# A change to a kernel

A Trainium2 kernel in raw Bass. Each change is traced through the code before it is run; then its result is given, and at the end why.

## The inputs

From the reference program:

~~~python
kernel_name = 'mk_early_fusion_d1_tok_img1024_r4_79979d'
~~~

The reference program's inputs, by name, type and shape:

~~~text
x: float32 [16, 3, 96, 96]
txt: float32 [16, 77, 256]
L0_tok_W: float32 [768, 256]
L0_tok_b: float32 [256]
L0_tok_cls_token: float32 [1, 1, 256]
L0_tok_pos_embedding: float32 [1, 37, 256]
L0_tok_gamma: float32 [256]
L0_tok_beta: float32 [256]
L0_attn_W_dq: float32 [128, 256]
L0_attn_W_uq: float32 [256, 128]
L0_attn_W_dkv: float32 [128, 256]
L0_attn_W_uk: float32 [256, 128]
L0_attn_W_uv: float32 [256, 128]
L0_attn_W_o: float32 [256, 256]
L0_ffn_w_gate: float32 [1024, 256]
L0_ffn_w_up: float32 [1024, 256]
L0_ffn_w_down: float32 [256, 1024]
~~~

## The kernel

This version passes the check below. Parts that the changes do not touch are left out, as marked.

~~~python
from contextlib import ExitStack
import concourse.bass as bass
from concourse import mybir
F32 = mybir.dt.float32
BF16 = mybir.dt.bfloat16
ALU = mybir.AluOpType
ACT = mybir.ActivationFunctionType
AX_X = mybir.AxisListType.X
P = 128
BATCH = 16
PAIRS = BATCH // 2
PATCH = 16
SIDE = 6
NPATCH = SIDE * SIDE
IMG = NPATCH + 1
TXT = 77
T = IMG + TXT
E = 256
EK = E // P
PK = 3 * PATCH * PATCH // P
B_AT = 64
ROWS = B_AT + IMG
HEADS = 16
HS = E // HEADS
LAT = 128
BANKS = 4
HPB = HEADS // BANKS
PARTS = 3
COPIES = 8
SHIFT = P - T
INNER = 1024
IK = INNER // P
HALF = INNER // 2
EPS = 1e-5
TINY = 1e-5
QMAX = 127.0
MAGIC = 1.5 * 2.0 ** 23
NEG = -1e30
def fusion_kernel(nc, patches, txt, tok_w, tok_b, cls, pos, gamma, beta, w_dq, w_uqT, w_dkv, w_uk,
                  w_uv, w_oT, w_gateT, w_upT, w_downT, identity, masks, out):
    with ExitStack() as ctx:
        def sb(name, shape, dt=F32):
            return ctx.enter_context(nc.sbuf_tensor(name, shape, dt))
        def psum(name, shape):
            return ctx.enter_context(nc.psum_tensor(name, shape, F32))
        def sem(name):
            return ctx.enter_context(nc.semaphore(name))
# ... lines 48 to 66 left out
        wg_f = sb("wg_f", [P, EK * INNER])
        wu_f = sb("wu_f", [P, EK * INNER])
        wd_f = sb("wd_f", [P, IK * E])
        wg = sb("wg", [P, EK, INNER], BF16)
        wu = sb("wu", [P, EK, INNER], BF16)
        wd = sb("wd", [P, IK, E], BF16)
        ones = sb("ones", [P, P])
        eps_t = sb("eps_t", [P, 2])
        w_abs = sb("w_abs", [P, 4])
        w_mean = sb("w_mean", [P, 4])
        w_inv = sb("w_inv", [P, 4])
        w_fac = sb("w_fac", [P, 4])
# ... lines 79 to 122 left out
        U_ps = psum("U_ps", [P, 512])
# ... lines 124 to 135 left out
        ld_ffn = sem("ld_ffn")
# ... lines 137 to 148 left out
        wabs = sem("wabs")
        wsum = sem("wsum")
        wscale = sem("wscale")
        wstep = sem("wstep")
        wternary = sem("wternary")
        s_emb_ps = sem("s_emb_ps")
        s_emb = sem("s_emb")
# ... lines 156 to 168 left out
        s_xnT = sem("s_xnT")
        s_qk_ps = sem("s_qk_ps")
        s_parta = sem("s_parta")
        s_rest = sem("s_rest")
# ... lines 173 to 177 left out
        s_v = sem("s_v")
# ... lines 179 to 182 left out
        s_nmT = sem("s_nmT")
# ... lines 184 to 187 left out
        s_y = sem("s_y")
# ... lines 189 to 210 left out
        N_CONST, N_TOK, N_ROW, N_ATTN, N_FFN, N_TXT = 80, 16, 96, 96, 48, 48
        ZERO_ROWS = 2
        def hrow(i, x, a=0, b=T):
            return h[a:b, bass.ds(i * 2 + x, 1), :].rearrange("p o e -> p (o e)")
        block = ctx.enter_context(nc.Block())
        @block.sync
        def _(sp):
            sp.dma_start(pat[:], patches[0]).then_inc(ld_pat, 16)
            sp.dma_start(w_emb[:], tok_w.rearrange("(k p) e -> p k e", p=P)).then_inc(ld_tok, 16)
            sp.dma_start(ident[:], identity).then_inc(ld_const, 16)
            sp.dma_start(dq_sb[:], w_dq).then_inc(ld_attn, 16)
            sp.dma_start(uqT_sb[:], w_uqT).then_inc(ld_attn, 16)
            sp.dma_start(dkv_sb[:], w_dkv).then_inc(ld_attn, 16)
            sp.dma_start(uk_sb[:], w_uk.rearrange("(k p) e -> p k e", p=P)).then_inc(ld_attn, 16)
            sp.dma_start(uv_sb[:], w_uv.rearrange("(k p) e -> p k e", p=P)).then_inc(ld_attn, 16)
            sp.dma_start(oT_sb[:], w_oT.rearrange("(k p) e -> p k e", p=P)).then_inc(ld_attn, 16)
            sp.dma_start(wg_f[:].rearrange("p (k e) -> p k e", k=EK),
                         w_gateT.rearrange("(k p) e -> p k e", p=P)).then_inc(ld_ffn, 16)
            sp.dma_start(wu_f[:].rearrange("p (k e) -> p k e", k=EK),
                         w_upT.rearrange("(k p) e -> p k e", p=P)).then_inc(ld_ffn, 16)
            sp.dma_start(wd_f[:].rearrange("p (k e) -> p k e", k=IK),
                         w_downT.rearrange("(k p) e -> p k e", p=P)).then_inc(ld_ffn, 16)
            def load_patches(i):
                sp.wait_ge(s_emb_ps, i)
                sp.dma_start(pat[:], patches[bass.ds(i, 1)].rearrange("o p k r -> (o p) k r"))\
                    .then_inc(ld_pat, 16)
            def store(i):
                sp.wait_ge(s_res, i * 2 + 1)
                sp.dma_start(out[bass.ds(i * 2, 1)].rearrange("o t e -> (o t) e"), res[0:T, 0])\
                    .then_inc(stored, 16)
                sp.wait_ge(s_res, i * 2 + 2)
                o = out[bass.ds(i * 2 + 1, 1)].rearrange("o t e -> (o t) e")
                sp.dma_start(o[IMG:IMG + B_AT], res[0:B_AT, 1]).then_inc(stored, 16)
                sp.dma_start(o[0:IMG], res[B_AT:ROWS, 1]).then_inc(stored, 16)
                sp.dma_start(o[ROWS:T], res[ROWS:T, 1]).then_inc(stored, 16)
            load_patches(1)
            load_patches(2)
            with sp.Fori(1, PAIRS - 2) as i:
                load_patches(i + 2)
                store(i - 1)
            for i in range(PAIRS - 2, PAIRS + 1):
                store(i - 1)
            sp.wait_ge(stored, PAIRS * 64)
        @block.gpsimd
        def _(pool):
            pool.memset(tokbias[:], 0.0).then_inc(zero_rows, 1)
            pool.memset(posrow[:], 0.0).then_inc(zero_rows, 1)
            pool.memset(nhalf[:], -0.5).then_inc(set_pool, 1)
            pool.memset(ones[:], 1.0).then_inc(set_pool, 1)
            pool.memset(stT[:], 0.0).then_inc(set_pool, 1)
            pool.memset(vone[:], 1.0).then_inc(set_pool, 1)
            pool.memset(eps_t[:], EPS).then_inc(set_pool, 1)
            pool.wait_ge(set_pool, 5)
            def embed(i):
                pool.wait_ge(s_emv, i + 1)
                pool.tensor_tensor(e_ve[0:ROWS], e_mv[0:ROWS, 1:2], eps_t[0:ROWS, 0:1], ALU.add).then_inc(s_eve, 1)
                pool.wait_ge(s_eve, i + 1)
                pool.tensor_tensor(e_rs[0:ROWS], e_ve[0:ROWS], nhalf[0:ROWS, 0:1], ALU.pow).then_inc(s_ers, 1)
            def ln1(i):
                pool.wait_ge(s_amv, i * 2 + 2)
                pool.tensor_tensor(a_ve[0:T], a_mv[0:T, :, 1], eps_t[0:T], ALU.add).then_inc(s_ave, 1)
                pool.wait_ge(s_ave, i + 1)
                pool.tensor_tensor(a_rs[0:T], a_ve[0:T], nhalf[0:T], ALU.pow).then_inc(s_ars, 1)
            def part_c(i, x):
                n = i * 2 + x
                pool.wait_ge(s_partb, n * 2 + 2)
                r = rest[0:T, x].rearrange("p (s h o d) -> p s h o d", s=2, h=HEADS, o=1)
                pool.tensor_tensor(stk[0:T, x, 0, :, 6:8], r[:, 0].broadcast_to([T, HEADS, 2, HS]),
                                   stk[0:T, x, 0, :, 3:4].broadcast_to([T, HEADS, 2, HS]),
                                   ALU.subtract).then_inc(s_partc, 1)
                pool.tensor_tensor(stk[0:T, x, 1, :, 2:6:3], r[:, 1].broadcast_to([T, HEADS, 2, HS]),
                                   stk[0:T, x, 1, :, 1:2].broadcast_to([T, HEADS, 2, HS]),
                                   ALU.subtract).then_inc(s_partc, 1)
            def ln2(i, x):
                pool.wait_ge(s_fmv, i * 2 + x + 1)
                pool.tensor_tensor(f_ve[0:T], f_mv[0:T, 1:2], eps_t[0:T, 0:1], ALU.add).then_inc(s_fve, 1)
                pool.wait_ge(s_fve, i * 2 + x + 1)
                pool.tensor_tensor(f_rs[0:T], f_ve[0:T], nhalf[0:T, 0:1], ALU.pow).then_inc(s_frs, 1)
            def iteration(i):
                ln2(i - 1, 0)
                part_c(i, 0)
                part_c(i, 1)
                ln2(i - 1, 1)
                embed(i + 1)
                ln1(i + 1)
            embed(0)
            ln1(0)
            part_c(0, 0)
            part_c(0, 1)
            embed(1)
            ln1(1)
            with pool.Fori(1, PAIRS - 1) as i:
                iteration(i)
            ln2(PAIRS - 2, 0)
            part_c(PAIRS - 1, 0)
            part_c(PAIRS - 1, 1)
            ln2(PAIRS - 2, 1)
            ln2(PAIRS - 1, 0)
            ln2(PAIRS - 1, 1)
        @block.scalar
        def _(act):
            act.dma_start(ident_h[:], masks[:, 0:P]).then_inc(ld_const, 16)
            act.dma_start(picks[:], masks[:, P:P * (BANKS + 2)].rearrange("p (m t) -> p m t", t=P)).then_inc(ld_const, 16)
            m = masks[:, P * (BANKS + 2):].rearrange("p (x m t) -> p x m t", x=2, t=T)
            act.dma_start(mask_sb[:], m[:, :, 0]).then_inc(ld_const, 16)
            act.dma_start(maxmask[:], m[:, :, 1:]).then_inc(ld_const, 16)
            act.wait_ge(zero_rows, ZERO_ROWS)
# ... lines 318 to 330 left out
            act.activation(w_qkv[:, :, 0:E], G_ps[:].rearrange("p (k e) -> p k e", k=EK), ACT.Copy,
                           scale=HS ** -0.5).then_inc(wq_sb, 1)
            act.copy(wqT[:].rearrange("p k e -> p (k e)"), U_ps[:]).then_inc(wq_sb, 1)
            act.wait_ge(keff_ps, 1)
            act.copy(kv_eff[:], G_ps[:]).then_inc(keff_sb, 1)
            act.wait_ge(wkv_ps, 1)
            act.copy(w_qkv[:, 0, E:3 * E], U_ps[:]).then_inc(wkv_sb, 1)
            act.wait_ge(wkv_ps, 2)
            act.copy(w_qkv[:, 1, E:3 * E], G_ps[:]).then_inc(wkv_sb, 1)
            def evac_xnT(i):
                act.wait_ge(s_xnT_ps, i + 1)
                act.copy(xnT[:].rearrange("p k t -> p (k t)"), M0[:, 0:EK * 2 * T]).then_inc(s_xnT, 1)
            def part_a(i, x):
                act.wait_ge(s_qk_ps, i * 2 + x + 1)
                q = M1[0:T].rearrange("p (s h o d) -> p s h o d", s=2, h=HEADS, o=1)
                act.copy(stk[0:T, x, 0, :, 0:3], q[:, 0].broadcast_to([T, HEADS, 3, HS])).then_inc(s_parta, 1)
                act.copy(stk[0:T, x, 1, :, 0:7:3], q[:, 1].broadcast_to([T, HEADS, 3, HS])).then_inc(s_parta, 1)
            def part_b(i, x):
                act.wait_ge(s_rest, i * 2 + x + 1)
                r = rest[0:T, x].rearrange("p (s h o d) -> p s h o d", s=2, h=HEADS, o=1)
                act.copy(stk[0:T, x, 0, :, 3:6], r[:, 0].broadcast_to([T, HEADS, 3, HS])).then_inc(s_partb, 1)
                act.copy(stk[0:T, x, 1, :, 1:8:3], r[:, 1].broadcast_to([T, HEADS, 3, HS])).then_inc(s_partb, 1)
            def evac_stack(i, x):
                for n in range(4):
                    act.wait_ge(s_stk_ps, (i * 2 + x) * 4 + n + 1)
                    act.copy(stT[:, n % 2, n // 2, 0:8 * T], St_ps[:, n, 0:8 * T]).then_inc(s_stk, 1)
            def evac_max(i, x):
                act.wait_ge(s_nmT_ps, i * 2 + x + 1)
                act.copy(maxmask[0:BANKS * PARTS, x].rearrange("p c t -> p (c t)"),
                         M1_h[0:BANKS * PARTS, 0:HPB * T]).then_inc(s_nmT, 1)
            def evac_v(i):
                act.wait_ge(s_v_ps, i + 1)
                act.copy(vone[0:T, :, :, 0:HS],
                         M0[0:T].rearrange("p (x h d) -> p x h d", x=2, h=HEADS)).then_inc(s_v, 1)
            def exp(i, x):
                for n in range(2):
                    act.wait_ge(s_st_ps, (i * 2 + x) * 2 + n + 1)
                    if not (i is 0 and x == 0):
                        act.wait_ge(s_y_ps, i * 2 + x)
                    act.activation(prob[0:T, 2 * n:2 * n + 2].rearrange("p g c t -> p g (c t)"),
                                   S_ps[0:T, 2 * n:2 * n + 2, 0:4 * T], ACT.Exp).then_inc(s_prob, 1)
            def tanh(i, x, n):
                act.wait_ge(s_gu_ps, (i * 2 + x) * 2 + n + 1)
                act.activation(th[0:T, n], G_ps[0:T], ACT.Tanh, scale=xs[0:T, 2:3]).then_inc(s_th, 1)
            def evac_hT(i, x):
                act.wait_ge(s_hT_ps, i * 2 + x + 1)
                act.copy(hT[:].rearrange("p k t -> p (k t)"), fT_ps[:, 0:IK * T]).then_inc(s_hT, 1)
            def quant(i, x):
                act.wait_ge(s_hs, (i * 2 + x) * 5 + 4)
                act.activation(hq[0:T], hid[0:T], ACT.Copy, scale=hs[0:T, 4:5], bias=MAGIC).then_inc(s_hq, 1)
            evac_xnT(0)
            part_a(0, 0)
            evac_v(0)
            part_b(0, 0)
            part_a(0, 1)
            part_b(0, 1)
            evac_stack(0, 0)
            evac_max(0, 0)
            exp(0, 0)
            evac_stack(0, 1)
            evac_max(0, 1)
            exp(0, 1)
            def ffn(i, x):
                tanh(i, x, 0)
                tanh(i, x, 1)
                quant(i, x)
                evac_hT(i, x)
            def iteration(i):
                evac_xnT(i)
                part_a(i, 0)
                evac_v(i)
                part_b(i, 0)
                part_a(i, 1)
                tanh(i - 1, 0, 0)
                part_b(i, 1)
                tanh(i - 1, 0, 1)
                evac_stack(i, 0)
                quant(i - 1, 0)
                evac_max(i, 0)
                exp(i, 0)
                evac_hT(i - 1, 0)
                evac_stack(i, 1)
                tanh(i - 1, 1, 0)
                evac_max(i, 1)
                tanh(i - 1, 1, 1)
                exp(i, 1)
                quant(i - 1, 1)
                evac_hT(i - 1, 1)
            with act.Fori(1, PAIRS) as i:
                iteration(i)
            ffn(PAIRS - 1, 0)
            ffn(PAIRS - 1, 1)
        @block.vector
        def _(dve):
            dve.wait_ge(ld_row, N_ROW)
            dve.tensor_tensor(tokbias[0:ROWS], tokbias[0:ROWS], posrow[0:ROWS], ALU.add).then_inc(set_dve, 1)
            def embed_stats(i):
                dve.wait_ge(s_emb_ps, i + 1)
                dve.tensor_tensor(emb[0:ROWS], emb_ps[0:ROWS], tokbias[0:ROWS], ALU.add).then_inc(s_emb, 1)
                dve.wait_ge(ld_txt, N_TXT)
                dve.wait_ge(s_emb, i + 1)
                dve.bn_stats(e_st[0:ROWS], emb[0:ROWS]).then_inc(s_est, 1)
                dve.wait_ge(ld_txt, N_TXT)
                dve.wait_ge(s_est, i + 1)
                dve.bn_aggr(e_mv[0:ROWS], e_st[0:ROWS]).then_inc(s_emv, 1)
            def embed_norm(i):
                dve.wait_ge(s_ers, i + 1)
                dve.tensor_scalar(embn[0:ROWS], emb[0:ROWS], e_mv[0:ROWS, 0:1], e_rs[0:ROWS, 0:1],
                                  ALU.subtract, ALU.mult).then_inc(s_embn, 1)
                dve.wait_ge(s_embn, i + 1)
                dve.tensor_tensor(emb[0:ROWS], embn[0:ROWS], gam[0:ROWS], ALU.mult).then_inc(s_embg, 1)
                dve.wait_ge(s_embg, i + 1)
                for x, at in ((0, 0), (1, B_AT)):
                    dve.tensor_tensor(hrow(i, x, at, at + IMG), emb[at:at + IMG], bet[at:at + IMG],
                                      ALU.add).then_inc(s_h[x], 1)
            def ln1_stats(i):
                for x in range(2):
                    dve.wait_ge(ld_txt, N_TXT)
                    dve.wait_ge(s_h[x], i + 1)
                    dve.bn_stats(a_st[0:T, x], hrow(i, x)).then_inc(s_ast[x], 1)
                for x in range(2):
                    dve.wait_ge(ld_txt, N_TXT)
                    dve.wait_ge(s_ast[x], i + 1)
                    dve.bn_aggr(a_mv[0:T, x], a_st[0:T, x]).then_inc(s_amv, 1)
            def ln1_norm(i):
                dve.wait_ge(s_ars, i + 1)
                if i is not 0:
                    dve.wait_ge(s_xnT_ps, i)
                for x in range(2):
                    dve.tensor_scalar(xn[0:T, x], hrow(i, x), a_mv[0:T, x, 0:1], a_rs[0:T, x:x + 1],
                                      ALU.subtract, ALU.mult).then_inc(s_xn, 1)
            def take_rest(i, x):
                n = i * 2 + x
                dve.wait_ge(s_parta, n * 2 + 2)
                dve.tensor_tensor(rest[0:T, x].rearrange("p (s h d) -> p s h d", s=2, h=HEADS),
                                  M1[0:T].rearrange("p (s h d) -> p s h d", s=2, h=HEADS),
                                  stk[0:T, x, :, :, 0], ALU.subtract).then_inc(s_rest, 1)
            def row_max(i, x):
                for j in range(BANKS):
                    dve.wait_ge(s_s_ps, (i * 2 + x) * 4 + j + 1)
                    dve.tensor_reduce(nmax[0:T, j * HPB:(j + 1) * HPB],
                                      S_ps[0:T, j, 0:HPB * T].rearrange("p (c k) -> p c k", c=HPB),
                                      AX_X, ALU.max, negate=True).then_inc(s_nmax, 1)
            def split_max(i, x):
                n = i * 2 + x
                dve.wait_ge(s_nmax, n * 4 + 4)
                whole = nmax[0:T].rearrange("p (j c) -> p j c", j=BANKS)
                left = nmax_r[0:T].rearrange("p (j c) -> p j c", j=BANKS)
                a, b, c = (nmax_p[0:T, :, :, k].rearrange("p c j -> p j c") for k in range(PARTS))
                dve.tensor_copy(a, whole).then_inc(s_nmp, 1)
                dve.wait_ge(s_nmp, n * 4 + 1)
                dve.tensor_tensor(left, whole, a, ALU.subtract).then_inc(s_nmp, 1)
                dve.wait_ge(s_nmp, n * 4 + 2)
                dve.tensor_copy(b, left).then_inc(s_nmp, 1)
                dve.wait_ge(s_nmp, n * 4 + 3)
                dve.tensor_tensor(c, left, b, ALU.subtract).then_inc(s_nmp, 1)
            def attn_out(i, x):
                dve.wait_ge(s_y_ps, i * 2 + x + 1)
                dve.reciprocal(rsum[0:T], Y_ps[0:T, :, HS]).then_inc(s_rsum, 1)
                dve.wait_ge(s_rsum, i * 2 + x + 1)
                dve.tensor_tensor(y[0:T].rearrange("p (h d) -> p h d", h=HEADS), Y_ps[0:T, :, 0:HS],
                                  rsum[0:T].rearrange("p (h o) -> p h o", o=1).broadcast_to([T, HEADS, HS]),
                                  ALU.mult).then_inc(s_y, 1)
                dve.wait_ge(s_y, i * 2 + x + 1)
                dve.tensor_tensor(hrow(i, x), hrow(i, x), y[0:T], ALU.add).then_inc(s_h2, 1)
            def ln2_stats(i, x):
                n = i * 2 + x
                dve.wait_ge(ld_txt, N_TXT)
                dve.wait_ge(s_h2, n + 1)
                dve.bn_stats(f_st[0:T], hrow(i, x)).then_inc(s_fst, 1)
                dve.wait_ge(ld_txt, N_TXT)
                dve.wait_ge(s_fst, n + 1)
                dve.bn_aggr(f_mv[0:T], f_st[0:T]).then_inc(s_fmv, 1)
            def ffn_in(i, x):
                n = i * 2 + x
                dve.wait_ge(s_frs, n + 1)
                dve.tensor_scalar(fx[0:T], hrow(i, x), f_mv[0:T, 0:1], f_rs[0:T, 0:1],
                                  ALU.subtract, ALU.mult).then_inc(s_fx, 1)
                dve.wait_ge(s_fx, n + 1)
                dve.tensor_reduce(xs[0:T, 0:1], fx[0:T], AX_X, ALU.max, apply_absolute_value=True).then_inc(s_xs, 1)
                dve.wait_ge(s_xs, n * 6 + 1)
                dve.tensor_scalar(xs[0:T, 1:2], xs[0:T, 0:1], TINY, None, ALU.max).then_inc(s_xs, 1)
                dve.wait_ge(s_xs, n * 6 + 2)
                dve.reciprocal(xs[0:T, 4:5], xs[0:T, 1:2]).then_inc(s_xs, 1)
                dve.tensor_scalar(xs[0:T, 2:3], xs[0:T, 1:2], w_fac[0:T, 0:1], None, ALU.mult).then_inc(s_xs, 1)
                dve.tensor_scalar(xs[0:T, 3:4], xs[0:T, 1:2], xs[0:T, 1:2], w_fac[0:T, 1:2],
                                  ALU.mult, ALU.mult).then_inc(s_xs, 1)
                dve.wait_ge(s_xs, n * 6 + 3)
                dve.tensor_scalar(xs[0:T, 5:6], xs[0:T, 4:5], QMAX, None, ALU.mult).then_inc(s_xs, 1)
                dve.wait_ge(s_xs, n * 6 + 6)
                dve.tensor_scalar(fq[0:T], fx[0:T], xs[0:T, 5:6], MAGIC, ALU.mult, ALU.add).then_inc(s_fq, 1)
                dve.wait_ge(s_fq, n + 1)
                dve.tensor_scalar(fqb[0:T], fq[0:T], MAGIC, None, ALU.subtract).then_inc(s_fqb, 1)
            def evac_fxT(i, x):
                dve.wait_ge(s_fxT_ps, i * 2 + x + 1)
                dve.tensor_copy(fxT[:].rearrange("p k t -> p (k t)"), fT_ps[:, 0:EK * T]).then_inc(s_fxT, 1)
            def gate_up(i, x, n):
                c = (i * 2 + x) * 2 + n
                dve.wait_ge(s_th, c + 1)
                dve.scalar_tensor_tensor(ga[0:T, n], th[0:T, n], 1.0, G_ps[0:T], ALU.add, ALU.mult).then_inc(s_ga, 1)
                dve.wait_ge(s_ga, c + 1)
                dve.tensor_tensor(hid[0:T, n * HALF:(n + 1) * HALF], ga[0:T, n], U_ps[0:T],
                                  ALU.mult).then_inc(s_hid, 1)
            def hidden_scale(i, x):
                n = i * 2 + x
                dve.wait_ge(s_hid, n * 2 + 2)
                dve.tensor_reduce(hs[0:T, 0:1], hid[0:T], AX_X, ALU.max, apply_absolute_value=True).then_inc(s_hs, 1)
                dve.wait_ge(s_hs, n * 5 + 1)
                dve.tensor_scalar(hs[0:T, 1:2], hs[0:T, 0:1], xs[0:T, 3:4], TINY, ALU.mult, ALU.max).then_inc(s_hs, 1)
                dve.wait_ge(s_hs, n * 5 + 2)
                dve.reciprocal(hs[0:T, 2:3], hs[0:T, 1:2]).then_inc(s_hs, 1)
                dve.wait_ge(s_hs, n * 5 + 3)
                dve.tensor_scalar(hs[0:T, 4:5], hs[0:T, 2:3], xs[0:T, 3:4], QMAX, ALU.mult, ALU.mult).then_inc(s_hs, 1)
                dve.tensor_scalar(hs[0:T, 5:6], hs[0:T, 1:2], w_fac[0:T, 2:3], None, ALU.mult).then_inc(s_hs, 1)
            def hidden_int(i, x):
                n = i * 2 + x
                dve.wait_ge(s_hq, n + 1)
                dve.tensor_scalar(hqb[0:T], hq[0:T], MAGIC, None, ALU.subtract).then_inc(s_hqb, 1)
            def ffn_out(i, x):
                n = i * 2 + x
                dve.wait_ge(s_d_ps, n + 1)
                dve.wait_ge(s_hs, n * 5 + 5)
                if i is not 0:
                    dve.wait_ge(stored, i * 64)
                dve.scalar_tensor_tensor(res[0:T, x], D_ps[0:T], hs[0:T, 5:6], hrow(i, x),
                                         ALU.mult, ALU.add).then_inc(s_res, 1)
            dve.wait_ge(set_dve, 1)
            dve.wait_ge(ld_tok, 3 * 16)
            embed_stats(0)
            embed_norm(0)
            dve.wait_ge(ld_txt, N_TXT)
            ln1_stats(0)
            ln1_norm(0)
            take_rest(0, 0)
            take_rest(0, 1)
            dve.wait_ge(ld_ffn, N_FFN)
            for n, w in enumerate((wg_f, wu_f, wd_f)):
                dve.tensor_reduce(w_abs[:, n:n + 1], w[:], AX_X, ALU.add, apply_absolute_value=True).then_inc(wabs, 1)
            dve.wait_ge(wsum, 1)
            dve.tensor_scalar(w_mean[:, 0:3], U_ps[:, 0:3], 1.0 / (E * INNER), TINY, ALU.mult, ALU.max).then_inc(wscale, 1)
            dve.wait_ge(wscale, 1)
            dve.reciprocal(w_inv[:, 0:3], w_mean[:, 0:3]).then_inc(wscale, 1)
            dve.tensor_scalar(w_fac[:, 0:1], w_mean[:, 0:1], 0.5 / QMAX, None, ALU.mult).then_inc(wscale, 1)
            dve.tensor_scalar(w_fac[:, 1:2], w_mean[:, 0:1], w_mean[:, 1:2], 0.5 / QMAX / QMAX,
                              ALU.mult, ALU.mult).then_inc(wscale, 1)
            dve.tensor_scalar(w_fac[:, 2:3], w_mean[:, 2:3], 1.0 / QMAX, None, ALU.mult).then_inc(wscale, 1)
            def ternary(n, w, wt):
                flat = wt[:].rearrange("p k e -> p (k e)")
                dve.wait_ge(wscale, 5)
                dve.tensor_scalar(w[:], w[:], w_inv[:, n:n + 1], MAGIC, ALU.mult, ALU.add).then_inc(wstep, 1)
                dve.wait_ge(wstep, 2 * n + 1)
                dve.tensor_scalar(flat, w[:], MAGIC, 1.0, ALU.subtract, ALU.min).then_inc(wstep, 1)
                dve.wait_ge(wstep, 2 * n + 2)
                dve.tensor_scalar(flat, flat, -1.0, None, ALU.max).then_inc(wternary, 1)
            ternary(0, wg_f, wg)
            row_max(0, 0)
            split_max(0, 0)
            embed_stats(1)
            ternary(1, wu_f, wu)
            embed_norm(1)
            row_max(0, 1)
            attn_out(0, 0)
            split_max(0, 1)
            ternary(2, wd_f, wd)
            attn_out(0, 1)
            ln2_stats(0, 0)
            ln1_stats(1)
            ln1_norm(1)
            def iteration(i, last=False):
                ffn_in(i - 1, 0)
                take_rest(i, 0)
                evac_fxT(i - 1, 0)
                take_rest(i, 1)
                ln2_stats(i - 1, 1)
                gate_up(i - 1, 0, 0)
                gate_up(i - 1, 0, 1)
                row_max(i, 0)
                split_max(i, 0)
                hidden_scale(i - 1, 0)
                ffn_in(i - 1, 1)
                hidden_int(i - 1, 0)
                if not last:
                    embed_stats(i + 1)
                evac_fxT(i - 1, 1)
                ffn_out(i - 1, 0)
                if not last:
                    embed_norm(i + 1)
                row_max(i, 1)
                split_max(i, 1)
                gate_up(i - 1, 1, 0)
                attn_out(i, 0)
                gate_up(i - 1, 1, 1)
                hidden_scale(i - 1, 1)
                ln2_stats(i, 0)
                if not last:
                    ln1_stats(i + 1)
                hidden_int(i - 1, 1)
                if not last:
                    ln1_norm(i + 1)
                attn_out(i, 1)
                ffn_out(i - 1, 1)
            with dve.Fori(1, PAIRS - 1) as i:
                iteration(i)
            iteration(PAIRS - 1, last=True)
            def ffn(i, x):
                ffn_in(i, x)
                evac_fxT(i, x)
                gate_up(i, x, 0)
                gate_up(i, x, 1)
                hidden_scale(i, x)
                hidden_int(i, x)
                ffn_out(i, x)
            ffn(PAIRS - 1, 0)
            ln2_stats(PAIRS - 1, 1)
            ffn(PAIRS - 1, 1)
        @block.tensor
        def _(pe):
            def transpose_xn(i):
                pe.wait_ge(s_xn, i * 2 + 2)
                if i is not 0:
                    pe.wait_ge(s_y, i * 2)
                for x in range(2):
                    for k in range(EK):
                        mm = pe.transpose(M0[:, (k * 2 + x) * T:(k * 2 + x + 1) * T],
                                          xn[0:T, x, k * P:(k + 1) * P], ident[0:T, 0:T])
                mm.then_inc(s_xnT_ps, 1)
            def project_qk(i, x):
                if x == 0:
                    pe.wait_ge(s_xnT, i + 1)
                    if i is not 0:
                        pe.wait_ge(s_nmT, i * 2)
                else:
                    pe.wait_ge(s_rest, i * 2 + 1)
                for k in range(EK):
                    mm = pe.matmul(M1[0:T], xnT[:, k, x * T:(x + 1) * T], w_qkv[:, k, 0:2 * E],
                                   start=k == 0, stop=k == EK - 1)
                mm.then_inc(s_qk_ps, 1)
            def project_v(i):
                for x in range(2):
                    for k in range(EK):
                        mm = pe.matmul(M0[0:T, x * E:(x + 1) * E], xnT[:, k, x * T:(x + 1) * T],
                                       w_qkv[:, k, 2 * E:3 * E], start=k == 0, stop=k == EK - 1)
                mm.then_inc(s_v_ps, 1)
            def stack(i, x):
                n = i * 2 + x
                pe.wait_ge(s_partc, n * 2 + 2)
                for m in range(4):
                    if m % 2 == 0 and not (i is 0 and x == 0):
                        pe.wait_ge(s_prob, n * 2 - 1 + m // 2)
                    for hd in range(8):
                        mm = pe.transpose(St_ps[:, m, hd * T:(hd + 1) * T],
                                          stk[0:T, x, m % 2, m // 2 * 8 + hd].rearrange("p g d -> p (g d)"),
                                          ident_h[0:T, 0:T])
                    mm.then_inc(s_stk_ps, 1)
            def scores(i, x):
                for j in range(BANKS):
                    if j % 2 == 0:
                        pe.wait_ge(s_stk, (i * 2 + x) * 4 + j + 2)
                    pe.matmul(S_ps[:, j, 0:HPB * T], picks[:, BANKS],
                              mask_sb[:, x:x + 1].broadcast_to([P, HPB, T]), start=True, stop=False)
                    for c in range(HPB):
                        at = (j % 2 * HPB + c) * T
                        mm = pe.matmul(S_ps[:, j, c * T:(c + 1) * T], stT[:, 0, j // 2, at:at + P], stT[:, 1, j // 2, at:at + T],
                                       start=False, stop=c == HPB - 1)
                    mm.then_inc(s_s_ps, 1)
            def scores_T(i, x):
                for j in range(BANKS):
                    pe.wait_ge(s_nmax, (i * 2 + x) * 4 + j + 1)
                    for c in range(HPB):
                        at = (j % 2 * HPB + c) * T
                        pe.matmul(S_ps[:, j, c * T:(c + 1) * T], stT[:, 1, j // 2, at:at + P], stT[:, 0, j // 2, at:at + T],
                                  start=c == 0, stop=False)
            def transpose_max(i, x):
                pe.wait_ge(s_nmp, (i * 2 + x) * 4 + 4)
                for c in range(HPB):
                    mm = pe.transpose(M1_h[0:BANKS * PARTS, c * T:(c + 1) * T],
                                      nmax_p[0:T, c].rearrange("p j k -> p (j k)"), ident_h[0:T, 0:T])
                mm.then_inc(s_nmT_ps, 1)
            def add_max_mask(i, x):
                pe.wait_ge(s_nmT, i * 2 + x + 1)
                for j in range(BANKS):
                    mm = pe.matmul(S_ps[:, j, 0:HPB * T], picks[:, j],
                                   maxmask[:, x].rearrange("p c t -> p (c t)"), start=False, stop=True)
                    if j % 2:
                        mm.then_inc(s_st_ps, 1)
            def values(i, x):
                pe.wait_ge(s_prob, (i * 2 + x) * 2 + 2)
                pe.wait_ge(s_v, i + 1)
                if x == 1:
                    pe.wait_ge(s_y, i * 2 + 1)
                for hd in range(HEADS):
                    mm = pe.matmul(Y_ps[0:T, hd], prob[0:T, hd // HPB, hd % HPB], vone[0:T, x, hd],
                                   start=True, stop=True)
                mm.then_inc(s_y_ps, 1)
            def embed(i):
                pe.wait_ge(ld_pat, (i + 1) * 16)
                for k in range(PK):
                    mm = pe.matmul(emb_ps[0:ROWS], pat[:, k], w_emb[:, k], start=k == 0, stop=k == PK - 1)
                mm.then_inc(s_emb_ps, 1)
            def transpose_fx(i, x):
                n = i * 2 + x
                pe.wait_ge(s_fqb, n + 1)
                if not (i is 0 and x == 0):
                    pe.wait_ge(s_hT, n)
                for k in range(EK):
                    mm = pe.transpose(fT_ps[:, k * T:(k + 1) * T], fqb[0:T, k * P:(k + 1) * P], ident_h[0:T, 0:T])
                mm.then_inc(s_fxT_ps, 1)
            def gate_up(i, x, n):
                c = (i * 2 + x) * 2 + n
                if n == 0:
                    pe.wait_ge(s_fxT, i * 2 + x + 1)
                    if not (i is 0 and x == 0):
                        pe.wait_ge(s_res, i * 2 + x)
                else:
                    pe.wait_ge(s_hid, c)
                for ps, w in ((G_ps, wg), (U_ps, wu)):
                    for k in range(EK):
                        mm = pe.matmul(ps[0:T], fxT[:, k], w[:, k, n * HALF:(n + 1) * HALF],
                                       start=k == 0, stop=k == EK - 1)
                mm.then_inc(s_gu_ps, 1)
            def transpose_hid(i, x):
                pe.wait_ge(s_hqb, i * 2 + x + 1)
                for k in range(IK):
                    mm = pe.transpose(fT_ps[:, k * T:(k + 1) * T], hqb[0:T, k * P:(k + 1) * P], ident_h[0:T, 0:T])
                mm.then_inc(s_hT_ps, 1)
            def down(i, x):
                pe.wait_ge(s_hT, i * 2 + x + 1)
                for k in range(IK):
                    mm = pe.matmul(D_ps[0:T], hT[:, k], wd[:, k], start=k == 0, stop=k == IK - 1)
                mm.then_inc(s_d_ps, 1)
# ... lines 761 to 774 left out
            mm.then_inc(keff_ps, 1)
            pe.wait_ge(keff_sb, 1)
            for k, ps in enumerate((U_ps, G_ps)):
                pe.matmul(ps[:], dkv_sb[:, k * P:(k + 1) * P], kv_eff[:], start=True, stop=True).then_inc(wkv_ps, 1)
            pe.wait_ge(set_pool, 5)
            transpose_xn(0)
            pe.wait_ge(s_emb, 1)
            pe.wait_ge(wkv_sb, 2)
            project_qk(0, 0)
            project_v(0)
            project_qk(0, 1)
            stack(0, 0)
            pe.wait_ge(wabs, 3)
            pe.matmul(U_ps[:, 0:3], ones[:], w_abs[:, 0:3], start=True, stop=True).then_inc(wsum, 1)
            scores(0, 0)
            scores_T(0, 0)
            pe.wait_ge(s_rest, 2)
            transpose_max(0, 0)
            add_max_mask(0, 0)
            embed(1)
            stack(0, 1)
            values(0, 0)
            scores(0, 1)
            scores_T(0, 1)
            pe.wait_ge(s_emb, 2)
            transpose_max(0, 1)
            add_max_mask(0, 1)
            values(0, 1)
            pe.wait_ge(wternary, 3)
            def iteration(i, last=False):
                transpose_xn(i)
                transpose_fx(i - 1, 0)
                project_qk(i, 0)
                project_v(i)
                gate_up(i - 1, 0, 0)
                project_qk(i, 1)
                gate_up(i - 1, 0, 1)
                stack(i, 0)
                scores(i, 0)
                scores_T(i, 0)
                pe.wait_ge(s_rest, i * 2 + 2)
                transpose_max(i, 0)
                add_max_mask(i, 0)
                transpose_hid(i - 1, 0)
                down(i - 1, 0)
                if not last:
                    pe.wait_ge(s_nmT, i * 2 + 1)
                    embed(i + 1)
                transpose_fx(i - 1, 1)
                stack(i, 1)
                gate_up(i - 1, 1, 0)
                scores(i, 1)
                values(i, 0)
                scores_T(i, 1)
                if not last:
                    pe.wait_ge(s_emb, i + 2)
                transpose_max(i, 1)
                gate_up(i - 1, 1, 1)
                add_max_mask(i, 1)
                transpose_hid(i - 1, 1)
                down(i - 1, 1)
                values(i, 1)
            with pe.Fori(1, PAIRS - 1) as i:
                iteration(i)
            iteration(PAIRS - 1, last=True)
            for x in range(2):
                transpose_fx(PAIRS - 1, x)
                gate_up(PAIRS - 1, x, 0)
                gate_up(PAIRS - 1, x, 1)
                transpose_hid(PAIRS - 1, x)
                down(PAIRS - 1, x)
def kernel(x, txt, L0_tok_W, L0_tok_b, L0_tok_cls_token, L0_tok_pos_embedding, L0_tok_gamma, L0_tok_beta,
           L0_attn_W_dq, L0_attn_W_uq, L0_attn_W_dkv, L0_attn_W_uk, L0_attn_W_uv, L0_attn_W_o,
           L0_ffn_w_gate, L0_ffn_w_up, L0_ffn_w_down):
    import ml_dtypes
    import numpy as np
# ... lines 851 to 865 left out
    for n, o in enumerate((order, order_b)):
# ... lines 867 to 869 left out
        masks[SHIFT:P, at + T:at + (1 + HPB) * T] = np.tile(m.T, (1, HPB))
# ... lines 871 to 879 left out
    args = {k: nc.dram_tensor(k, v.shape, mybir.dt.from_np(v.dtype), kind="ExternalInput").ap()
            for k, v in arrays.items()}
    out = nc.dram_tensor("out", (BATCH, T, E), F32, kind="ExternalOutput").ap()
# ... lines 883 to 886 left out
~~~

## The check

Each version is built for the chip and then run in the instruction-level simulator with its race detector on. The run must end, and the outputs must be finite and agree with the reference within bounds. A version can fail by a data race, a semaphore race, a deadlock, NaN or inf, wrong values, a read of memory that it has not written, or a refusal by the build. The simulator fills memory that was never written with NaN and refuses most reads of bytes that still belong to an earlier tile.

## Change 1, to the kernel above

~~~diff
--- before.py
+++ after.py
@@ -286,26 +286,21 @@
                 pool.tensor_tensor(f_ve[0:T], f_mv[0:T, 1:2], eps_t[0:T, 0:1], ALU.add).then_inc(s_fve, 1)
                 pool.wait_ge(s_fve, i * 2 + x + 1)
                 pool.tensor_tensor(f_rs[0:T], f_ve[0:T], nhalf[0:T, 0:1], ALU.pow).then_inc(s_frs, 1)
-            def iteration(i):
-                ln2(i - 1, 0)
+            def iteration(i, last=False):
                 part_c(i, 0)
                 part_c(i, 1)
-                ln2(i - 1, 1)
-                embed(i + 1)
-                ln1(i + 1)
+                if i is not 0:
+                    ln2(i - 1, 1)
+                if not last:
+                    embed(i + 1)
+                    ln1(i + 1)
+                ln2(i, 0)
             embed(0)
             ln1(0)
-            part_c(0, 0)
-            part_c(0, 1)
-            embed(1)
-            ln1(1)
+            iteration(0)
             with pool.Fori(1, PAIRS - 1) as i:
                 iteration(i)
-            ln2(PAIRS - 2, 0)
-            part_c(PAIRS - 1, 0)
-            part_c(PAIRS - 1, 1)
-            ln2(PAIRS - 2, 1)
-            ln2(PAIRS - 1, 0)
+            iteration(PAIRS - 1, last=True)
             ln2(PAIRS - 1, 1)
         @block.scalar
         def _(act):
@@ -378,48 +373,46 @@
             def quant(i, x):
                 act.wait_ge(s_hs, (i * 2 + x) * 5 + 4)
                 act.activation(hq[0:T], hid[0:T], ACT.Copy, scale=hs[0:T, 4:5], bias=MAGIC).then_inc(s_hq, 1)
+            def iteration(i, last=False):
+                ffn = i is not 0
+                part_b(i, 0)
+                part_a(i, 1)
+                if ffn:
+                    tanh(i - 1, 0, 0)
+                evac_v(i)
+                part_b(i, 1)
+                evac_stack(i, 0)
+                if ffn:
+                    tanh(i - 1, 0, 1)
+                    quant(i - 1, 0)
+                evac_max(i, 0)
+                exp(i, 0)
+                if ffn:
+                    evac_hT(i - 1, 0)
+                evac_stack(i, 1)
+                if not last:
+                    evac_xnT(i + 1)
+                if ffn:
+                    tanh(i - 1, 1, 0)
+                    tanh(i - 1, 1, 1)
+                evac_max(i, 1)
+                exp(i, 1)
+                if ffn:
+                    quant(i - 1, 1)
+                    evac_hT(i - 1, 1)
+                if not last:
+                    part_a(i + 1, 0)
             evac_xnT(0)
             part_a(0, 0)
-            evac_v(0)
-            part_b(0, 0)
-            part_a(0, 1)
-            part_b(0, 1)
-            evac_stack(0, 0)
-            evac_max(0, 0)
-            exp(0, 0)
-            evac_stack(0, 1)
-            evac_max(0, 1)
-            exp(0, 1)
-            def ffn(i, x):
-                tanh(i, x, 0)
-                tanh(i, x, 1)
-                quant(i, x)
-                evac_hT(i, x)
-            def iteration(i):
-                evac_xnT(i)
-                part_a(i, 0)
-                evac_v(i)
-                part_b(i, 0)
-                part_a(i, 1)
-                tanh(i - 1, 0, 0)
-                part_b(i, 1)
-                tanh(i - 1, 0, 1)
-                evac_stack(i, 0)
-                quant(i - 1, 0)
-                evac_max(i, 0)
-                exp(i, 0)
-                evac_hT(i - 1, 0)
-                evac_stack(i, 1)
-                tanh(i - 1, 1, 0)
-                evac_max(i, 1)
-                tanh(i - 1, 1, 1)
-                exp(i, 1)
-                quant(i - 1, 1)
-                evac_hT(i - 1, 1)
-            with act.Fori(1, PAIRS) as i:
+            iteration(0)
+            with act.Fori(1, PAIRS - 1) as i:
                 iteration(i)
-            ffn(PAIRS - 1, 0)
-            ffn(PAIRS - 1, 1)
+            iteration(PAIRS - 1, last=True)
+            for x in range(2):
+                tanh(PAIRS - 1, x, 0)
+                tanh(PAIRS - 1, x, 1)
+                quant(PAIRS - 1, x)
+                evac_hT(PAIRS - 1, x)
         @block.vector
         def _(dve):
             dve.wait_ge(ld_row, N_ROW)
@@ -562,18 +555,18 @@
             ln1_stats(0)
             ln1_norm(0)
             take_rest(0, 0)
-            take_rest(0, 1)
-            dve.wait_ge(ld_ffn, N_FFN)
-            for n, w in enumerate((wg_f, wu_f, wd_f)):
-                dve.tensor_reduce(w_abs[:, n:n + 1], w[:], AX_X, ALU.add, apply_absolute_value=True).then_inc(wabs, 1)
-            dve.wait_ge(wsum, 1)
-            dve.tensor_scalar(w_mean[:, 0:3], U_ps[:, 0:3], 1.0 / (E * INNER), TINY, ALU.mult, ALU.max).then_inc(wscale, 1)
-            dve.wait_ge(wscale, 1)
-            dve.reciprocal(w_inv[:, 0:3], w_mean[:, 0:3]).then_inc(wscale, 1)
-            dve.tensor_scalar(w_fac[:, 0:1], w_mean[:, 0:1], 0.5 / QMAX, None, ALU.mult).then_inc(wscale, 1)
-            dve.tensor_scalar(w_fac[:, 1:2], w_mean[:, 0:1], w_mean[:, 1:2], 0.5 / QMAX / QMAX,
-                              ALU.mult, ALU.mult).then_inc(wscale, 1)
-            dve.tensor_scalar(w_fac[:, 2:3], w_mean[:, 2:3], 1.0 / QMAX, None, ALU.mult).then_inc(wscale, 1)
+            def weight_scales():
+                dve.wait_ge(ld_ffn, N_FFN)
+                for n, w in enumerate((wg_f, wu_f, wd_f)):
+                    dve.tensor_reduce(w_abs[:, n:n + 1], w[:], AX_X, ALU.add, apply_absolute_value=True).then_inc(wabs, 1)
+                dve.wait_ge(wsum, 1)
+                dve.tensor_scalar(w_mean[:, 0:3], U_ps[:, 0:3], 1.0 / (E * INNER), TINY, ALU.mult, ALU.max).then_inc(wscale, 1)
+                dve.wait_ge(wscale, 1)
+                dve.reciprocal(w_inv[:, 0:3], w_mean[:, 0:3]).then_inc(wscale, 1)
+                dve.tensor_scalar(w_fac[:, 0:1], w_mean[:, 0:1], 0.5 / QMAX, None, ALU.mult).then_inc(wscale, 1)
+                dve.tensor_scalar(w_fac[:, 1:2], w_mean[:, 0:1], w_mean[:, 1:2], 0.5 / QMAX / QMAX,
+                                  ALU.mult, ALU.mult).then_inc(wscale, 1)
+                dve.tensor_scalar(w_fac[:, 2:3], w_mean[:, 2:3], 1.0 / QMAX, None, ALU.mult).then_inc(wscale, 1)
             def ternary(n, w, wt):
                 flat = wt[:].rearrange("p k e -> p (k e)")
                 dve.wait_ge(wscale, 5)
@@ -582,73 +575,83 @@
                 dve.tensor_scalar(flat, w[:], MAGIC, 1.0, ALU.subtract, ALU.min).then_inc(wstep, 1)
                 dve.wait_ge(wstep, 2 * n + 2)
                 dve.tensor_scalar(flat, flat, -1.0, None, ALU.max).then_inc(wternary, 1)
-            ternary(0, wg_f, wg)
-            row_max(0, 0)
-            split_max(0, 0)
-            embed_stats(1)
-            ternary(1, wu_f, wu)
-            embed_norm(1)
-            row_max(0, 1)
-            attn_out(0, 0)
-            split_max(0, 1)
-            ternary(2, wd_f, wd)
-            attn_out(0, 1)
-            ln2_stats(0, 0)
-            ln1_stats(1)
-            ln1_norm(1)
             def iteration(i, last=False):
-                ffn_in(i - 1, 0)
-                take_rest(i, 0)
-                evac_fxT(i - 1, 0)
+                ffn = i is not 0
+                if ffn:
+                    evac_fxT(i - 1, 0)
                 take_rest(i, 1)
-                ln2_stats(i - 1, 1)
-                gate_up(i - 1, 0, 0)
-                gate_up(i - 1, 0, 1)
+                if ffn:
+                    attn_out(i - 1, 1)
+                    ln2_stats(i - 1, 1)
+                    gate_up(i - 1, 0, 0)
+                    gate_up(i - 1, 0, 1)
+                else:
+                    weight_scales()
+                if not last:
+                    embed_stats(i + 1)
+                if ffn:
+                    hidden_scale(i - 1, 0)
                 row_max(i, 0)
                 split_max(i, 0)
-                hidden_scale(i - 1, 0)
-                ffn_in(i - 1, 1)
-                hidden_int(i - 1, 0)
-                if not last:
-                    embed_stats(i + 1)
-                evac_fxT(i - 1, 1)
-                ffn_out(i - 1, 0)
+                if ffn:
+                    hidden_int(i - 1, 0)
+                    ffn_in(i - 1, 1)
+                else:
+                    ternary(0, wg_f, wg)
                 if not last:
                     embed_norm(i + 1)
+                    ln1_stats(i + 1)
+                if ffn:
+                    evac_fxT(i - 1, 1)
+                    ffn_out(i - 1, 0)
+                else:
+                    ternary(1, wu_f, wu)
+                if not last:
+                    ln1_norm(i + 1)
+                if ffn:
+                    gate_up(i - 1, 1, 0)
                 row_max(i, 1)
                 split_max(i, 1)
-                gate_up(i - 1, 1, 0)
+                if ffn:
+                    gate_up(i - 1, 1, 1)
                 attn_out(i, 0)
-                gate_up(i - 1, 1, 1)
-                hidden_scale(i - 1, 1)
+                if ffn:
+                    hidden_scale(i - 1, 1)
                 ln2_stats(i, 0)
-                if not last:
-                    ln1_stats(i + 1)
-                hidden_int(i - 1, 1)
-                if not last:
-                    ln1_norm(i + 1)
-                attn_out(i, 1)
-                ffn_out(i - 1, 1)
+                if ffn:
+                    hidden_int(i - 1, 1)
+                else:
+                    ternary(2, wd_f, wd)
+                ffn_in(i, 0)
+                if ffn:
+                    ffn_out(i - 1, 1)
+                if not last:
+                    take_rest(i + 1, 0)
+            iteration(0)
             with dve.Fori(1, PAIRS - 1) as i:
                 iteration(i)
             iteration(PAIRS - 1, last=True)
-            def ffn(i, x):
-                ffn_in(i, x)
-                evac_fxT(i, x)
-                gate_up(i, x, 0)
-                gate_up(i, x, 1)
-                hidden_scale(i, x)
-                hidden_int(i, x)
-                ffn_out(i, x)
-            ffn(PAIRS - 1, 0)
+            evac_fxT(PAIRS - 1, 0)
+            attn_out(PAIRS - 1, 1)
             ln2_stats(PAIRS - 1, 1)
-            ffn(PAIRS - 1, 1)
+            gate_up(PAIRS - 1, 0, 0)
+            gate_up(PAIRS - 1, 0, 1)
+            hidden_scale(PAIRS - 1, 0)
+            hidden_int(PAIRS - 1, 0)
+            ffn_in(PAIRS - 1, 1)
+            evac_fxT(PAIRS - 1, 1)
+            ffn_out(PAIRS - 1, 0)
+            gate_up(PAIRS - 1, 1, 0)
+            gate_up(PAIRS - 1, 1, 1)
+            hidden_scale(PAIRS - 1, 1)
+            hidden_int(PAIRS - 1, 1)
+            ffn_out(PAIRS - 1, 1)
         @block.tensor
         def _(pe):
             def transpose_xn(i):
                 pe.wait_ge(s_xn, i * 2 + 2)
                 if i is not 0:
-                    pe.wait_ge(s_y, i * 2)
+                    pe.wait_ge(s_v, i)
                 for x in range(2):
                     for k in range(EK):
                         mm = pe.transpose(M0[:, (k * 2 + x) * T:(k * 2 + x + 1) * T],
@@ -666,6 +669,8 @@
                                    start=k == 0, stop=k == EK - 1)
                 mm.then_inc(s_qk_ps, 1)
             def project_v(i):
+                if i is not 0:
+                    pe.wait_ge(s_y, i * 2)
                 for x in range(2):
                     for k in range(EK):
                         mm = pe.matmul(M0[0:T, x * E:(x + 1) * E], xnT[:, k, x * T:(x + 1) * T],
@@ -713,9 +718,11 @@
                                    maxmask[:, x].rearrange("p c t -> p (c t)"), start=False, stop=True)
                     if j % 2:
                         mm.then_inc(s_st_ps, 1)
-            def values(i, x):
+            def values(i, x, last=False):
                 pe.wait_ge(s_prob, (i * 2 + x) * 2 + 2)
                 pe.wait_ge(s_v, i + 1)
+                if not last:
+                    pe.wait_ge(s_xnT, i + 2)
                 if x == 1:
                     pe.wait_ge(s_y, i * 2 + 1)
                 for hd in range(HEADS):
@@ -781,64 +788,62 @@
             pe.wait_ge(s_emb, 1)
             pe.wait_ge(wkv_sb, 2)
             project_qk(0, 0)
-            project_v(0)
-            project_qk(0, 1)
-            stack(0, 0)
-            pe.wait_ge(wabs, 3)
-            pe.matmul(U_ps[:, 0:3], ones[:], w_abs[:, 0:3], start=True, stop=True).then_inc(wsum, 1)
-            scores(0, 0)
-            scores_T(0, 0)
-            pe.wait_ge(s_rest, 2)
-            transpose_max(0, 0)
-            add_max_mask(0, 0)
-            embed(1)
-            stack(0, 1)
-            values(0, 0)
-            scores(0, 1)
-            scores_T(0, 1)
-            pe.wait_ge(s_emb, 2)
-            transpose_max(0, 1)
-            add_max_mask(0, 1)
-            values(0, 1)
-            pe.wait_ge(wternary, 3)
             def iteration(i, last=False):
-                transpose_xn(i)
-                transpose_fx(i - 1, 0)
-                project_qk(i, 0)
+                ffn = i is not 0
+                project_qk(i, 1)
+                if ffn:
+                    gate_up(i - 1, 0, 0)
                 project_v(i)
-                gate_up(i - 1, 0, 0)
-                project_qk(i, 1)
-                gate_up(i - 1, 0, 1)
                 stack(i, 0)
+                if ffn:
+                    gate_up(i - 1, 0, 1)
+                else:
+                    pe.wait_ge(wabs, 3)
+                    pe.matmul(U_ps[:, 0:3], ones[:], w_abs[:, 0:3], start=True, stop=True).then_inc(wsum, 1)
+                if not last:
+                    pe.wait_ge(s_rest, i * 2 + 2)
+                    embed(i + 1)
                 scores(i, 0)
                 scores_T(i, 0)
-                pe.wait_ge(s_rest, i * 2 + 2)
+                if last:
+                    pe.wait_ge(s_rest, i * 2 + 2)
+                else:
+                    pe.wait_ge(s_emb, i + 2)
                 transpose_max(i, 0)
+                if ffn:
+                    transpose_hid(i - 1, 0)
                 add_max_mask(i, 0)
-                transpose_hid(i - 1, 0)
-                down(i - 1, 0)
-                if not last:
-                    pe.wait_ge(s_nmT, i * 2 + 1)
-                    embed(i + 1)
-                transpose_fx(i - 1, 1)
+                if ffn:
+                    down(i - 1, 0)
+                    transpose_fx(i - 1, 1)
                 stack(i, 1)
-                gate_up(i - 1, 1, 0)
+                if ffn:
+                    gate_up(i - 1, 1, 0)
+                if not last:
+                    transpose_xn(i + 1)
                 scores(i, 1)
-                values(i, 0)
+                if ffn:
+                    gate_up(i - 1, 1, 1)
+                values(i, 0, last)
                 scores_T(i, 1)
-                if not last:
-                    pe.wait_ge(s_emb, i + 2)
                 transpose_max(i, 1)
-                gate_up(i - 1, 1, 1)
+                if ffn:
+                    transpose_hid(i - 1, 1)
                 add_max_mask(i, 1)
-                transpose_hid(i - 1, 1)
-                down(i - 1, 1)
-                values(i, 1)
+                if ffn:
+                    down(i - 1, 1)
+                if not last:
+                    project_qk(i + 1, 0)
+                transpose_fx(i, 0)
+                values(i, 1, last)
+            iteration(0)
+            pe.wait_ge(wternary, 3)
             with pe.Fori(1, PAIRS - 1) as i:
                 iteration(i)
             iteration(PAIRS - 1, last=True)
             for x in range(2):
-                transpose_fx(PAIRS - 1, x)
+                if x == 1:
+                    transpose_fx(PAIRS - 1, 1)
                 gate_up(PAIRS - 1, x, 0)
                 gate_up(PAIRS - 1, x, 1)
                 transpose_hid(PAIRS - 1, x)
~~~

### Trace

1. Hunks in order.
 - Pool: `iteration` becomes part_c(i,0), part_c(i,1), ln2(i-1,1), embed(i+1), ln1(i+1), ln2(i,0). It touches f_ve, f_rs, e_*, a_*.
 - ACT: one skewed `iteration` ends with part_a(i+1,0) and has evac_xnT(i+1) inside. `quant(i-1,1)` stays after `exp(i,1)`. It touches xnT, stk, hq, hT, prob.
 - DVE setup: the weight scales move into `weight_scales()` (U_ps[:,0:3], wabs, wsum, wscale).
 - DVE: `iteration` is skewed. attn_out(i-1,1) moves to the next trip; ffn_in(i,0) and take_rest(i+1,0) move to the end.
 - PE transpose_xn: the wait is s_v instead of s_y (M0).
 - PE project_v: gains the s_y wait (M0).
 - PE values: gains `pe.wait_ge(s_xnT, i + 2)`.
 - PE order: project_qk(i+1,0), transpose_xn(i+1) and transpose_fx(i,0) move into the trip before; both transpose_hid calls now stand before add_max_mask.
 - PE tail: transpose_fx only for x == 1.

2. M0. The allocation lines are left out, but the printed waits suggest that M0 also holds the Y_ps results. Can transpose_xn(i+1) overwrite values still to be read? project_v(i) waits `s_y, i * 2`, so both outputs of pair i-1 have been read. transpose_xn(i+1) waits `s_v, i+1`, so evac_v(i) is done. values(i,0) waits `s_xnT, i + 2`, so evac_xnT(i+1) is done. At i=0: s_v ≥ 1, then s_xnT ≥ 2. Each change of owner has its wait.

3. M1 (which appears to serve q/k, emb_ps and M1_h). project_qk(i,1) waits s_rest 2i+1. embed(i+1) waits s_rest 2i+2, after which take_rest(i,1) has read M1, and that op itself waited for part_a(i,1). transpose_max(i,0) waits s_emb i+2, incremented after emb_ps is read. project_qk(i+1,0) waits s_nmT 2i+2. Nothing overwrites M1 early.

4. xnT and xn. evac_xnT(i+1) waits s_xnT_ps i+2; transpose_xn(i+1) follows project_v(i) on PE, and the Trainium skill says that matmuls complete in program order, so the xnT readers are finished. ln1_norm(i+1) waits s_xnT_ps i+1 before rewriting xn. Both hold.

5. rest, stk, xs, fqb. take_rest(i+1,0) waits for part_a(i+1,0), hence for project_qk(i+1,0), which follows stack(i,0) and stack(i,1); these waited s_partc 4i+2 and 4i+4, so part_b and part_c have read rest. ffn_in(i,0) follows hidden_int(i-1,1), whose s_hq wait implies that both tanh reads of xs are done. fqb is free once evac_fxT(i-1,1) has passed s_fxT_ps. These are safe.

6. Pool against DVE. ln2(i-1,1) needs s_fmv 2i, from DVE ln2_stats(i-1,1), which stands before embed_stats(i+1). ln2(i,0) needs s_fmv 2i+1, and DVE ffn_in(i,0) waits s_frs 2i+1 later. The orders agree on both sides.

7. Trip 0. ffn is False, so no tanh, quant or transpose_hid runs.
 - PE: project_qk(0,1), project_v(0), stack(0,0), wait wabs 3, matmul to U_ps, embed(1). DVE: take_rest(0,1), weight_scales, embed_stats(1). No circle here.
 - transpose_xn(1) needs s_xn 4 from ln1_norm(1), which DVE reaches after ternary(1). scores(0,1) follows.
 - transpose_max(0,1), then add_max_mask(0,1) waits s_nmT 2 from evac_max(0,1); exp(0,1) follows.
 - transpose_fx(0,0) waits s_fqb 1 from ffn_in(0,0), which needs ln2_stats(0,0) after attn_out(0,0); values(0,0) precedes it on PE. Then `pe.wait_ge(wternary, 3)` is met, ternary(2) being earlier on DVE than ffn_in(0,0).
 Trip 0 completes.

8. Trip 1, the x=0 half. On PE, transpose_hid(0,0) stands before add_max_mask(1,0). Can it block exp(1,0) in a circle? It waits s_hqb 1, from hidden_int(0,0), which waits s_hq 1, from quant(0,0). ACT issues `quant(i - 1, 0)` before `evac_max(i, 0)` and `exp(i, 0)`. quant(0,0) needs s_hs 4 from hidden_scale(0,0), which DVE runs before row_max(1,0). So quant does not depend on add_max_mask(1,0); the chain runs through.

9. Trip 1, the x=1 half. The PE order is
 `transpose_max(i, 1)`, `transpose_hid(i - 1, 1)`, `add_max_mask(i, 1)`.
 With i=1, transpose_hid(0,1) executes `pe.wait_ge(s_hqb, i * 2 + x + 1)`, which is s_hqb ≥ 2.
 Who gives the second s_hqb? Only DVE hidden_int(0,1), after `dve.wait_ge(s_hq, n + 1)`, s_hq ≥ 2.
 Who gives the second s_hq? Only ACT quant(0,1). On ACT the order is
 `evac_max(i, 1)`, `exp(i, 1)`, then `quant(i - 1, 1)`.
 exp(1,1) begins with `act.wait_ge(s_st_ps, (i * 2 + x) * 2 + n + 1)`, which for n=0 is s_st_ps ≥ 7.

10. Can s_st_ps reach 7 any other way? add_max_mask increments it twice a call (odd j). Calls (0,0), (0,1), (1,0) give 6. The seventh comes only from add_max_mask(1,1), which stands behind transpose_hid(0,1) on PE. So PE waits for s_hqb 2, DVE for s_hq 2, and ACT for s_st_ps 7: a closed circle. The kernel before the change had add_max_mask(i,1) ahead of transpose_hid(i-1,1), which is why the same ACT order was harmless there.

11. Could an engine pass its wait out of order? The Trainium skill gives each engine its own instruction stream and says only that TensorE can pull a LDWEIGHTS ahead of matmuls already in flight, with matmuls starting in program order. A wait in PE's stream holds the add_max_mask matmuls behind it. ACT is strict FIFO, so quant cannot pass exp. The circle is independent of timing.

12. Remaining places. SP load_patches(i+2) needs embed(i+1) done, issued in trip i, and store(i-1) needs s_res 2i from ffn_out at the end of DVE trip i; no further circle. The tail calls quant after the tanh pair and with no exp in front, so it would run by itself, but it is never reached. Hidden allocation lines do not bear on the circle.

13. Weighing: the buffer hand-overs traced hold, and trip 0 ends. In trip 1 the three-engine circle PE transpose_hid(0,1), DVE hidden_int(0,1), ACT exp(1,1) before quant(0,1) is met on every schedule, so the run is expected to stop there without finishing.

Verdict before the run: it deadlocks (chance of passing: 2 in 100).

### Result

The version deadlocked.

~~~text
DeadlockException: Deadlock detected!
simulate(): machine quiescent with 45 timeline(s) still parked — deadlock:
  core 0 I-180: parked on SemWait { wait: SyncWait { sync_type: semaphore, id: 143, ant_name: Some("s_partb"), wait_mode: sem_ge_reg, wait_value: None, wait_reg: Some("Pool_tmp_177") }, receive_overhead_ns: 35 }
  core 0 I-1841: parked on SemWait { wait: SyncWait { sync_type: semaphore, id: 176, ant_name: Some("s_hqb"), wait_mode: sem_ge_reg, wait_value: None, wait_reg: Some("PE_tmp_1690") }, receive_overhead_ns: 29 }
~~~

## Trying a fix

Steps 9 and 10 found this fault: the parked PE wait on s_hqb is transpose_hid(0,1) standing before add_max_mask(1,1). Pool's s_partb wait is downstream. The repair must let the seventh s_st_ps be issued before that wait; swapping these PE calls does so.

~~~diff
--- before.py
+++ after.py
@@ -828,8 +828,7 @@
                 scores_T(i, 1)
                 transpose_max(i, 1)
+                add_max_mask(i, 1)
                 if ffn:
                     transpose_hid(i - 1, 1)
-                add_max_mask(i, 1)
-                if ffn:
                     down(i - 1, 1)
                 if not last:
~~~

add_max_mask(i,1) needs only evac_max(i,1), which ACT issues before exp(i,1). Then exp, quant(i-1,1), hidden_int(i-1,1) and transpose_hid(i-1,1) follow in turn. No semaphore count changes, and the x=0 half keeps its order. The remaining risk is a second fault in later trips or in left-out aliases of PSUM tensors that the deadlock hid; the printed hand-overs and the tail order show none. Chance of passing: 91 in 100.

The patched version passed the check.

The run confirms that swapping the x = 1 pair removes the stop and that no second fault was hidden behind it in the simulator; the patched version was not run on a chip. The patch cures the fault. It gives up one part of the change, the x = 1 `transpose_hid` ahead of `add_max_mask`. Moving ACT's `quant(i - 1, 1)` before `exp(i, 1)` would be another place to mend, untested; so the "must" of the try is too strict, for that repair would leave the seventh s_st_ps behind the PE wait and still open the circle.

## Why change 1 failed

A wait holds everything that follows it in its engine's stream, so a wait may not stand ahead of work on which its own producer depends through other engines. This rests on the code and on the in-order queues that the Trainium skill describes. Before the change, `add_max_mask(i, 1)` stood ahead of `transpose_hid(i - 1, 1)`, so ACT's `exp(i, 1)` before `quant(i - 1, 1)` did no harm. A chip would hang too; not run.

The trace in hindsight. The forecast of a deadlock was right. Steps 9 and 10 decided it, and their count of s_st_ps recounts correctly. Step 8 rightly cleared the x = 0 half, because `quant(i - 1, 0)` stands before `exp(i, 0)` on ACT; the patched version keeps that half as changed and passes. Steps 2 and 3 guessed which buffers share M0 and M1, since the allocation lines are left out; the circle does not use that. The patched version settles the remaining doubts of steps 2 to 7 and 12 as far as a simulator can, for it changes only the x = 1 order.

To carry over. When engine streams are re-ordered for software pipelining, take each wait, on any engine, whose place among the other work of its stream has changed, and follow its producer through the other engines' orders, to see that it does not depend on work behind the wait: here hid transpose, hidden_int, quant, exp and back to the mask matmul. Do it for each half separately, as ACT put quant before exp for x = 0 but after it for x = 1.
